# A change to a kernel

A Trainium2 kernel in raw Bass. Each change is traced through the code before it is run; then its result is given, and at the end why.

## The inputs

From the reference program:

~~~python
kernel_name = 'mk_gps_d1_gnn_r8_08c565'
~~~

The reference program's inputs, by name, type and shape:

~~~text
x: float32 [6250, 256]
src: int32 [100000]
dst: int32 [100000]
edge_attr_64: float32 [100000, 64]
node_vec1: float32 [6250, 1]
L0_gnn_W_self: float32 [256, 256]
L0_gnn_W_func: float32 [256, 256]
L0_gnn_W_att: float32 [1, 576]
L0_mix_Wq: float32 [256, 256]
L0_mix_bq: float32 [256]
L0_mix_Wk: float32 [256, 256]
L0_mix_bk: float32 [256]
L0_mix_Wv: float32 [256, 256]
L0_mix_bv: float32 [256]
L0_mix_Wo: float32 [256, 256]
L0_mix_bo: float32 [256]
L0_mix_W1: float32 [256, 1024]
L0_mix_b1: float32 [1024]
L0_mix_W2: float32 [1024, 256]
L0_mix_b2: float32 [256]
L0_mix_ln1_g: float32 [256]
L0_mix_ln1_b: float32 [256]
L0_mix_ln2_g: float32 [256]
L0_mix_ln2_b: float32 [256]
L0_ffn_router_w1: float32 [256, 128]
L0_ffn_router_b1: float32 [128]
L0_ffn_router_w2: float32 [128, 6]
L0_ffn_router_b2: float32 [6]
L0_ffn_expert_w1: float32 [6, 256, 256]
L0_ffn_expert_b1: float32 [6, 256]
L0_ffn_expert_w2: float32 [6, 256, 256]
L0_ffn_expert_b2: float32 [6, 256]
L0_ffn_expert_w3: float32 [6, 256, 256]
L0_ffn_expert_b3: float32 [6, 256]
~~~

## The kernel

This version passes the check below. Parts that the changes do not touch are left out, as marked.

~~~python
from contextlib import ExitStack
import concourse.bass as bass
from concourse import mybir
F32 = mybir.dt.float32
I32 = mybir.dt.int32
U32 = mybir.dt.uint32
BF16 = mybir.dt.bfloat16
F32R = mybir.dt.float32r
ALU = mybir.AluOpType
ACT = mybir.ActivationFunctionType
AX = mybir.AxisListType
N, D = 6250, 256
E, ED = 100000, 64
R = 125
GROUP = 2 * R
GROUPS = N // GROUP
BLOCKS = N // R
LISTS = E // R
KEYS = 8
STEPS = 850
QS, CS = 85, 10
JH = CS // 2
LROW = CS * R
RUN = 17
# ... lines 25 to 35 stand in the diff
EXPERTS = 6
PART = 3
ZS = STEPS // GROUPS
AHEAD = 10
STOCK = 8
APART = 1e3
# ... lines 42 to 49 left out
PRODUCTS = [("blocks", 0, 0), ("blocks", 0, 1)] + [(kind, g, j) for i in range(1, GROUPS + 1) for kind, g, j in
            [("func", i - 1, 0), ("func", i - 1, 1), ("kv", i - 1, 0), ("kv", i - 1, 1)]
            + ([("index", i - 8, 0)] if 8 <= i < 12 else [])] + [("spread", k, h) for k in range(PART) for h in range(2)]
SLOT = {p: n for n, p in enumerate(PRODUCTS)}
READ_BY = {"func": "scored", "kv": "p1_phi", "index": "a_done", "blocks": "spread"}
# ... lines 55 to 63 left out
T = 128
# ... lines 65 to 71 left out
TILES = tuple((2 * GROUP * n + EXPERTS * (T - 1)) // T for n in PARTS)
# ... lines 73 to 75 left out
PART_OF = [k for k, n in enumerate(PARTS) for _ in range(n)]
TPART = [k for k, n in enumerate(TILES) for _ in range(n)]
# ... lines 78 to 88 left out
def freed(eng, sem, count):
    if not (isinstance(count, int) and count <= 0):
        eng.wait_ge(sem, count)
def repeated(eng, n, body, first=0, peeled=1):
    for i in range(first, first + peeled):
        body(i)
    with eng.Fori(first + peeled, n) as i:
        body(i)
def build(nc, x, src, dst, attr, wselfT, wfuncT, wfunc, att_nodes, att_edge, wq, wk, wv, wo, w1, w2,
# ... lines 98 to 100 left out
    with ctx:
        def sb(name, shape, dt=F32, stack=ctx):
            return stack.enter_context(nc.sbuf_tensor(name, shape, dt))
        sems = {}
        def s(name):
            if name not in sems:
                sems[name] = ctx.enter_context(nc.semaphore(name))
            return sems[name]
        xn_rows = nc.dram_tensor("xn_rows", (N, D), F32).ap()
        xnT_d = nc.dram_tensor("xnT_d", (GROUPS, 128, 2 * GROUP), F32).ap()
# ... lines 111 to 120 left out
        sorted_d = [nc.dram_tensor(f"sorted_d{p}", (n * (GROUPS - 1) * 128, D), F32).ap() for p, n in enumerate(FILLS)]
        y_d = [nc.dram_tensor(f"y_d{p}", (T * n, D), F32).ap() for p, n in enumerate(TILES)]
# ... lines 123 to 125 left out
        ident = sb("ident", [128, 128])
# ... lines 127 to 141 left out
        b1_c = sb("b1_c", [128, FC])
# ... lines 143 to 178 left out
        before = sb("before", [TABLES, 1])
        gates = sb("gates", [RUNS, TABLES + 2 + 3, RUN])
# ... lines 181 to 194 left out
        xn_in, xnT_in = w(0, [R, 2, D]), w(1, [128, 2, GROUP])
        f_self = w(1, [R, 2, D])
        n_x = [w(4 + k, [R, 2, D]) for k in range(LN)]
        n_xT = [w(k, [128, 2, GROUP]) for k in (2, 3, 0, 1)]
# ... lines 199 to 208 left out
        m_q, m_e, m_r, m_n = w(2, [128, 2, GROUP]), w(3, [128, 2, GROUP]), w(4, [128, 2, GROUP]), w(5, [128, 2, GROUP])
        m_z, m_y, m_yb, m_yT = w(6, [R, 2, D]), w(7, [R, 2, D]), w(8, [R, 2, D]), w(9, [128, 2, GROUP])
        m_h = w(10, [128, FC, GROUP], 4)
        m_z2, m_o = w(14, [R, 2, D]), w(15, [R, 2, D])
        c_x1, c_xT = [w(8, [R, 2, D]), w(9, [R, 2, D])], [w(10, [128, 2, GROUP]), w(11, [128, 2, GROUP])]
        c_rh = [w(12, [128, 2 * GROUP])[:, k * GROUP:(k + 1) * GROUP] for k in range(2)]
# ... lines 215 to 262 left out
        wo_s = sb("wo_s", [128, 2, D], stack=place)
        w1_s = sb("w1_s", [128, 2, FF], stack=place)
        w2_s = sb("w2_s", [128, FC, D], stack=place)
        kvbd = sb("kvbd", [128, 2, 128], stack=place)
        ksbd = sb("ksbd", [128, 2, 128], stack=place)
# ... lines 268 to 289 left out
        bank = [ctx.enter_context(nc.psum_tensor(f"bank{i}", [128, 512], F32)) for i in range(8)]
        def pt(b):
            return bank[b][:, 0:2 * GROUP].rearrange("p (c n) -> p c n", c=2)
        def pr_(b):
            return bank[b][0:R, :].rearrange("p (j n) -> p j n", j=2)
        def ph(b):
            return bank[b][:, :].rearrange("p (c n) -> p c n", c=2)
# ... lines 297 to 304 left out
            b = blocks_of_part(p - 1)
            z, m = k - TILE0[p] - BACK, TILES[p] - BACK
            return [] if z < 0 else [b[a] for a in range(z * len(b) // m, (z + 1) * len(b) // m)]
        def last_blocks():
            return blocks_of_part(len(PARTS) - 1)
        assert all(TILES[p] - BACK >= 2 * PARTS[p - 1] for p in range(1, len(PARTS)))
# ... lines 311 to 320 stand in the diff
        def _(sp):
            def load(sem, dst_, src_):
                sp.dma_start(dst_, src_).then_inc(s(sem), 16)
            def load_rows(sem, dst_, src_):
                for a, b in ((0, SPLIT), (SPLIT, R)):
                    sp.dma_start(dst_[a:b], src_[a:b]).then_inc(s(sem), 16)
            with nc.allow_non_contiguous_dma(reason="one index of each pair of edge tiles"):
# ... lines 328 to 362 left out
            def mix_weights(k):
                if k < 6:
                    load("w2_in", rv[:, k, :], rowvecs[k:k + 1, :].to_broadcast([R, D]))
                else:
                    to, src_ = ((wq_s[:], cols(wq)), (wo_s[:], cols(wo)), (w1_s[:], cols(w1)), (w2_s[:], cols(w2)),
                                (bv_bc[:], bkv[:, D:2 * D].to_broadcast([128, D])), (bq_c[:], bq), (b1_c[:], b1),
# ... lines 369 to 402 left out
            def relative_in(k):
                freed(sp, s("k_pe"), scored(k - 1, "s2"))
# ... lines 405 to 419 left out
            sp.wait_ge(s("kv_done"), 1)
# ... lines 421 to 436 left out
            fill_v = [t.rearrange("(g a p) d -> g p a d", a=FILLS[p], p=128) for p, t in enumerate(sorted_d)]
# ... lines 438 to 445 left out
            for i in range(GROUPS):
# ... lines 447 to 455 left out
                if i < GROUPS - 1:
                    run_in(2 * i + 3)
                    relative_in(2 * i + 3)
                    for p, n in enumerate(FILLS):
# ... lines 460 to 466 left out
            sp.wait_ge(s("m_q"), GROUPS)
# ... lines 468 to 515 left out
        def _(pool):
# ... lines 517 to 524 left out
            own.did(pool.memset(ident[:], 0.0))
            own.did(pool.memset(bmask[:], 1.0))
            own.settle()
            pool.affine_select(out=ident[:], in_=ident[:], compare_op=ALU.not_equal, fill=1.0, base=0,
# ... lines 529 to 590 left out
        def _(pe):
            def mm(o, l, r, first, last_, **kw):
                return pe.matmul(o, l, r, start=first, stop=last_, **kw)
            pe.wait_ge(s("tab_v"), 1)
            pe.wait_ge(s("consts"), 4)
            for c in range(CS):
                for k in range(KEYS):
                    last = mm(bank[1][0:QS, c:c + 1], below[:, k, c::CS], ones_p[0:LISTS // KEYS, 0:1], k == 0, k == KEYS - 1)
            last.then_inc(s("tab_ps"), 1)
            pe.wait_ge(s("w_in"), 16 * LOADS_EARLY)
            for c in range(2):
                for o in range(2):
                    last = mm(bank[0][:, 2 * c:2 * c + 2], wfunc_s[:, o, c * 128:(c + 1) * 128],
# ... lines 604 to 609 left out
            def its_bank(kind, g, j):
                return bank[ROTATION[SLOT[kind, g, j] % len(ROTATION)]]
            def bank_read(kind, g, j):
                n = SLOT[kind, g, j] - len(ROTATION)
                if n >= 0:
                    was, g0, j0 = PRODUCTS[n]
                    pe.wait_ge(s(READ_BY[was]), g0 + 1 if was == "index" else 2 * g0 + j0 + 1)
            def transposes(g):
                pe.wait_ge(s("normed"), g + 1)
                freed(pe, s("columns"), g)
                for c in range(2):
                    for j in range(2):
                        last = pe.transpose(pt(2)[:, c, j * R:(j + 1) * R], n_x[g % LN][:, j, c * 128:(c + 1) * 128],
                                            ident[0:R, 0:R])
                last.then_inc(s("turned"), 1)
            def func(g, j):
                pe.wait_ge(s("columns"), g + 1)
                bank_read("func", g, j)
                for c in range(2):
                    last = mm(its_bank("func", g, j)[0:R, 0:D + 2], n_xT[g % XB][:, c, j * R:(j + 1) * R], wfuncT_s[:, c, :],
                              c == 0, c == 1)
                last.then_inc(s("func"), 1)
            def kv_part(g, j):
                bank_read("kv", g, j)
                to = its_bank("kv", g, j)
                for c in range(2):
                    mm(to[0:R, :], n_xT[g % XB][:, c, j * R:(j + 1) * R], wkv_s[:, c, :], c == 0, False,
                       skip_group_check=True)
                last = mm(to[0:R, 0:D], ones_p[0:PART, 0:R], bk_p[:, PART, :], False, True, skip_group_check=True)
                last.then_inc(s("p1_kv"), 1)
            def kv_sum(g, j):
                pe.wait_ge(s("p1_phi"), 2 * g + j + 1)
                pe.wait_ge(s("p1_v"), 2 * g + j + 1)
                for c in range(2):
                    last = mm(bank[7][:, c * 129:(c + 1) * 129], p_phi[g % PB][:, j, c * 128:(c + 1) * 128],
                              p_v[g % PB][j][:, c, :], False, False, skip_group_check=True)
                last.then_inc(s("p1_sum"), 1)
            def index_columns(a):
                pe.wait_ge(s("l_done"), a // 2 + 1)
                bank_read("index", a, 0)
                for j in range(JH):
                    k = JH * (a % 2) + j
                    last = pe.transpose(its_bank("index", a, 0)[0:R, j * QS:(j + 1) * QS], (src_f, rel_l)[a // 2][:, k * R:(k + 1) * R],
                                        ident[0:QS, 0:QS])
                last.then_inc(s("a_ps"), 1)
            pe.wait_ge(s("v_ones"), 2 * PB + FB + 3)
            mm(bank[7][:, 0:258], zeros[:, 0:128], zeros[:, 0:258], True, False, skip_group_check=True)
            for i in range(GROUPS + 3):
# ... lines 658 to 666 left out
                if i == GROUPS + 2:
                    pe.wait_ge(s("scored"), 2 * GROUPS)
                    pe.transpose(bank[2][0:BLOCKS, 0:R], sc[:], ident[0:R, 0:R]).then_inc(s("look_ps"), 1)
# ... lines 670 to 672 left out
                if i == 0:
                    pe.wait_ge(s("tab_v"), 5)
                    for c in range(CS):
                        last = pe.transpose(its_bank("blocks", 0, c // JH)[0:BLOCKS, c % JH * QS:(c % JH + 1) * QS], blocks_oh[:, c, :],
                                            ident[0:QS, 0:QS])
                    last.then_inc(s("tab_ps"), 1)
            mm(bank[7][:, 0:258], zeros[:, 0:128], zeros[:, 0:258], False, True,
               skip_group_check=True).then_inc(s("kv_done"), 1)
            pe.wait_ge(s("spread"), 2)
            pe.wait_ge(s("s2_parts"), PART)
            for k in range(PART):
                for h in range(2):
                    bank_read("spread", k, h)
                    last = mm(its_bank("spread", k, h)[0:R, 0:JH * QS], s2_b[:, k, 0:R], spread[:, h * JH * QS:(h + 1) * JH * QS],
# ... lines 687 to 690 left out
            def queries(g):
                pe.wait_ge(s("m_xnT"), 16 * (g + 1))
                freed(pe, s("l_self"), g)
                for o in range(2):
                    for c in range(2):
                        last = mm(pt(0)[:, o, :], wq_s[:, c, o * 128:(o + 1) * 128], xnT_in[:, c, :], c == 0, c == 1)
                last.then_inc(s("m_q"), 1)
            def self_part(g):
                pe.wait_ge(s("m_qread"), 2 * (g + 1))
                pe.wait_ge(s("m_min"), 2 * (g + 1))
                for j in range(2):
                    for c in range(2):
                        last = mm(pr_(0)[:, j, :], xnT_in[:, c, j * R:(j + 1) * R], wself_s[:, c, :], c == 0, c == 1)
# ... lines 704 to 715 stand in the diff
                for j in range(2):
                    for c in range(2):
                        last = mm(pr_(1)[:, j, :], m_e[:, c, j * R:(j + 1) * R], wo_s[:, c, :], c == 0, c == 1)
# ... lines 719 to 735 stand in the diff
                    pe.wait_ge(s("m_hread"), g * 8 + 8)
                if j == 0 and h == 0:
                    freed(pe, s("m_z2"), g)
                for f in range(h * FC // 2, (h + 1) * FC // 2):
                    last = mm(pr_(7)[:, j, :], m_h[:, f, j * R:(j + 1) * R], w2_s[:, f, :], f == 0, f == FC - 1)
                if h == 1:
                    last.then_inc(s("m_d"), 1)
            def look_up(k):
                pe.wait_ge(s("k_dve"), scored(k, "oh"))
                for z in range(RUN):
                    q, c = divmod(RUN * k + z, CS)
                    last = mm(k_look[:, PART * z:PART * (z + 1)], rel_oh[0:R, z * R:z * R + 128], s2_p[:, c * QS + q, :], True, True)
                last.then_inc(s("k_pe"), 1)
            def turn_scores(k):
                pe.wait_ge(s("k_dve"), scored(k, "u1"))
                pe.transpose(k_turn, k_u[:], ident[0:R, 0:R]).then_inc(s("k_pe"), 1)
            def ends(k):
                pe.wait_ge(s("k_dve"), scored(k, "sb"))
                mm(k_ends[:, 0:RUN], k_b[:, 0:1], ident[0:RUN, 0:RUN], True, True)
                mm(k_ends[:, RUN:2 * RUN], k_b[:, R - 1:R], ident[0:RUN, 0:RUN], True, True).then_inc(s("k_pe"), 1)
            def carried(k):
                pe.wait_ge(s("k_dve"), scored(k, "row"))
                mm(k_col, k_rows[0:1, 0, :], ones_row[:, 0:1], True, True)
                mm(k_moved, ones_row[:, 0:R], k_rows[0:1, 2, :], True, True).then_inc(s("k_pe"), 1)
            def turn_back(k):
# ... lines 761 to 779 stand in the diff
                freed(pe, s("summed"), n - 1)
                mm(bank[3 + n % 2][0:R, 0:D + 1], onehot[:, n % AHEAD, :], ring[:, n % RING, 0:D + 1], True, True).then_inc(s("stepped"), 1)
            def steps(i, z0, z1):
                for z in range(z0, z1):
                    step(i * ZS + z)
            def body(i, more=True):
                steps(i, 0, 1)
                if more:
                    queries(i + 1)
# ... lines 789 to 792 left out
                if more:
                    attention(i + 1)
# ... lines 795 to 804 left out
                steps(i, 18, 20)
                down(i, 1, 0)
                steps(i, 20, 22)
                down(i, 1, 1)
                steps(i, 22, 30)
                if more:
# ... lines 811 to 820 stand in the diff
            for n in range(-LEAD, 0):
                scores(n)
            for i in range(GROUPS):
                body(i, i < GROUPS - 1)
            def residual(g):
                k = g % CBUF
# ... lines 827 to 829 left out
                mm(to, ident[0:R, 0:R], c_xn[k], True, False)
                pe.wait_ge(s("c_have"), 2 * g + 2)
                mm(to, ident[0:R, 0:R], c_self[k], False, True).then_inc(s("c_gnn"), 1)
            def norm_turn(g):
                pe.wait_ge(s("normed"), GROUPS + 2 * (g + 1))
                freed(pe, s("c_xT"), g)
                for c in range(2):
                    for j in range(2):
                        last = pe.transpose(pt(1)[:, c, j * R:(j + 1) * R],
                                            accv[:, 2 * g + j, c * 128:(c + 1) * 128], ident[0:R, 0:R])
                last.then_inc(s("c_T1"), 1)
            def router(g):
                pe.wait_ge(s("c_xT"), g + 1)
                freed(pe, s("c_lg"), g - 1)
                for c in range(2):
                    last = mm(bank[3 + 4 * (g % 2)][:, 0:GROUP], rw1_s[:, c, :], c_xT[g % 2][:, c, :], c == 0, c == 1)
                last.then_inc(s("c_rh_ps"), 1)
            def logits(g):
                pe.wait_ge(s("c_rh"), g + 1)
                for j in range(2):
                    last = mm(bank[3 + 4 * (g % 2)][0:R, 256 + 8 * j:256 + 8 * j + EXPERTS],
                              c_rh[g % 2][:, j * R:(j + 1) * R], rw2_s[:], True, True)
                last.then_inc(s("c_lg_ps"), 1)
            def ranks(p):
# ... lines 854 to 856 left out
                to = bank[RANKS_IN[p]]
                mm(to[0:R, 280:280 + n], tri, r_m[:, 0:n], True, False)
                mm(to[0:R, 280:280 + n], ones, r_cum[:, 0:n], False, True)
                mm(to[0:R, 272:272 + EXPERTS], ones, r_e[:, 0, :], True, True).then_inc(s("r_ps"), 1)
# ... lines 861 to 873 left out
            def choose(k):
                p = TPART[k]
                if p not in experts:
                    pe.wait_ge(s("slots"), p + 1)
                    _, experts[p] = nc.values_load_multi_w_load_instructions(
                        te_i[:, p * EPACK:(p + 1) * EPACK], engines=[mybir.EngineType.PE], min_val=0, max_val=(1 << 24) - 1,
                        skip_runtime_bounds_check_because="seven counts of five comparisons each, packed by route_slots")
                z = k - TILE0[p]
                return bass.ds(((experts[p][z % EPACK] >> (3 * (z // EPACK))) & 7).with_bounds(min_val=0, max_val=EXPERTS - 1), 1)
            def tile_turn(k):
                pe.wait_ge(s(f"third_in{k % 3}"), 16 * (2 * AIN[k % 3] + k // 3 + 1))
                freed(pe, s("g_xT"), k)
                for c in range(2):
                    for j in range(JT):
                        last = pe.transpose(ph(0)[:, c, j * 128:(j + 1) * 128], g_x[k % 3][:, j, c * 128:(c + 1) * 128],
                                            ident[:])
                last.then_inc(s("g_T"), 1)
            def layer1(k):
# ... lines 892 to 894 left out
                for o in range(2):
                    for c in range(2):
                        last = mm(ph(2 + k % 2)[:, o, 0:T], g_w1[k % 2][:, c, o * 128:(o + 1) * 128],
                                  g_xT[k % 2][:, c, 0:T], c == 0, c == 1)
                last.then_inc(s("g_h1"), 1)
            def layer2(k):
# ... lines 901 to 903 left out
                for o in range(2):
                    for c in range(2):
                        last = mm(ph(4 + k % 2)[:, o, 0:T], g_w2[k % 2][:, c, o * 128:(o + 1) * 128],
                                  g_h1[k % 2][:, c, 0:T], c == 0, c == 1)
                last.then_inc(s("g_h2"), 1)
            def layer3(k):
# ... lines 910 to 912 left out
                for j in range(JT):
                    for c in range(2):
                        last = mm(ph(6 + k % 2)[:, j, :], g_h2[k % 2][:, c, j * 128:(j + 1) * 128],
# ... lines 916 to 934 left out
        def _(act):
            def ln_rstd(g, var_ready, ln_done, rstd_done, v, l, r):
                act.wait_ge(s(var_ready), 2 * g + 2)
                act.activation(l[:], v[:, :, 1], ACT.Ln, bias=eps_c[:]).then_inc(s(ln_done), 1)
# ... lines 939 to 941 left out
            def n_rstd(g):
                m, l, r = (mv, lnv, rstd) if g % 2 == 0 else (mv2, lnv2, rstd2)
                act.wait_ge(s("var"), 2 * g + 2)
                act.activation(l[:], m[:, :, 1], ACT.Ln, bias=eps_c[:]).then_inc(s("ln"), 1)
# ... lines 946 to 948 left out
            def n_columns(g):
# ... lines 950 to 952 left out
                act.activation(n_xT[g % XB], pt(2), ACT.Copy).then_inc(s("columns"), 1)
            def func_copy(g, j):
# ... lines 955 to 957 left out
                of = bank[ROTATION[SLOT["func", g, j] % len(ROTATION)]]
                act.activation(f_s[g % FB][:, j, 0:D], of[0:R, 0:D], ACT.Copy).then_inc(s("f_done"), 1)
                act.activation(f_s[g % FB][:, j, D + 1:D + 2], of[0:R, D:D + 1], ACT.Copy).then_inc(s("f_done"), 1)
                act.activation(sc[:, 2 * g + j:2 * g + j + 1], of[0:R, D + 1:D + 2], ACT.Copy).then_inc(s("scored"), 1)
# ... lines 962 to 965 left out
            def kv_parts(g, j):
                act.wait_ge(s("p1_kv"), 2 * g + j + 1)
                kv = bank[ROTATION[SLOT["kv", g, j] % len(ROTATION)]][0:R, :]
# ... lines 969 to 971 left out
                act.activation(p_v[g % PB][j][:, :, 0:128], kv[:, D:2 * D].rearrange("p (c n) -> p c n", c=2),
                               ACT.Copy).then_inc(s("p1_v"), 1)
                act.wait_ge(s("p1_exp"), 4 * g + 2 * j + 1)
                act.activation(kv[:, 0:D], kv[:, 0:D], ACT.Relu).then_inc(s("p1_exp"), 1)
            act.wait_ge(s("v_ones"), 2 * PB + FB + 3)
            for i in range(GROUPS + 3):
# ... lines 978 to 987 left out
                if i == 1:
                    act.wait_ge(s("tab_ps"), 3)
                    for h in range(2):
                        act.activation(spread[:, h * JH * QS:(h + 1) * JH * QS],
                                       bank[ROTATION[SLOT["blocks", 0, h]]][0:BLOCKS, 0:JH * QS], ACT.Copy).then_inc(s("spread"), 1)
            act.wait_ge(s("look_ps"), 2)
            for k in range(PART):
                for h in range(2):
                    act.activation(s2_p[:, h * JH * QS:(h + 1) * JH * QS, k],
                                   bank[ROTATION[SLOT["spread", k, h] % len(ROTATION)]][0:R, 0:JH * QS],
                                   ACT.Copy).then_inc(s("s2_spread"), 1)
            def m_queries(g):
                act.wait_ge(s("m_min"), 2 * (g + 1))
                freed(act, s("m_o_ps"), g)
                act.activation(m_e, m_q, ACT.Exp).then_inc(s("m_exp"), 1)
                freed(act, s("m_phi"), g)
                for o in range(2):
                    act.activation(m_r[:, o], pt(0)[:, o], ACT.Relu, bias=bq_c[:, o:o + 1]).then_inc(s("m_qread"), 1)
            def m_norm(g):
                ln_rstd(GROUPS + g, "var", "ln", "rstd", mv, lnv, rstd)
# ... lines 1008 to 1018 stand in the diff
            def distances(n):
                freed(act, s("stepped"), n - AHEAD + 1)
                act.activation(onehot[:, n % AHEAD, :], iota_r[:], ACT.Abs, bias=a_rel_v[:, n:n + 1], scale=-1.0).then_inc(s("far"), 1)
            def shares(n):
                k, z = divmod(n, RUN)
                if z == 0:
                    act.wait_ge(s("k_dve"), scored(k, "ap"))
                act.wait_ge(s("far"), n + 1)
                one = onehot[:, n % AHEAD, :]
                act.activation(one, one, ACT.Exp, bias=a_p[:, k % 2, z:z + 1], scale=-APART).then_inc(s("onehot"), 1)
            def rescale(k):
                act.wait_ge(s("k_dve"), scored(k, "cm"))
# ... lines 1031 to 1039 stand in the diff
                    distances(n + STOCK + 1)
                if 0 <= n + STOCK < STEPS:
                    shares(n + STOCK)
            def selections(i, z0, z1):
                for z in range(z0, z1):
                    select(i * ZS + z)
# ... lines 1046 to 1064 left out
            def self_copy(i):
                act.wait_ge(s("l_self_ps"), i + 1)
                freed(act, s("self_out"), 32 * i)
                act.activation(l_self, pr_(0), ACT.Copy).then_inc(s("l_self"), 1)
# ... lines 1069 to 1071 left out
            def clear(a, b):
                return act.activation(acc[:, a:b], zeros[0:R, 0:1].to_broadcast([R, b - a]), ACT.Copy).then_inc(s("cleared"), 1)
            m_norm(0)
            act.wait_ge(s("kv_done"), 1)
# ... lines 1076 to 1082 left out
            for n in range(-LEAD, 0):
# ... lines 1084 to 1086 left out
            def have_self(g):
# ... lines 1088 to 1090 left out
                for j in range(2):
                    act.activation(c_self[k][:, j], c_self[k][:, j], ACT.Copy,
                                   scale=have[:, 2 * g + j:2 * g + j + 1]).then_inc(s("c_have"), 1)
            def row_rstd(g):
                act.wait_ge(s("var"), 4 * GROUPS + 2 * g + 2)
                act.activation(lnv_b[:, 2 * g:2 * g + 2], mv_b[:, 2 * g:2 * g + 2, 1], ACT.Ln, bias=eps_c[:]).then_inc(s("ln"), 1)
# ... lines 1097 to 1099 left out
            def norm_copy(g):
                act.wait_ge(s("c_T1"), g + 1)
                freed(act, s("c_rh_ps"), g - 1)
                act.activation(c_xT[g % 2], pt(1), ACT.Copy).then_inc(s("c_xT"), 1)
            def router_relu(g):
                act.wait_ge(s("c_rh_ps"), g + 1)
                freed(act, s("c_lg_ps"), g - 1)
                act.activation(c_rh[g % 2], bank[3 + 4 * (g % 2)][:, 0:GROUP], ACT.Relu,
                               bias=rb1_c[:]).then_inc(s("c_rh"), 1)
# ... lines 1109 to 1130 left out
            def turned(k):
                act.wait_ge(s("g_T"), k + 1)
                freed(act, s("g_h1"), k - 1)
                act.activation(g_xT[k % 2][:, :, 0:T], ph(0)[:, :, 0:T], ACT.Copy).then_inc(s("g_xT"), 1)
            def relu1(k):
# ... lines 1136 to 1138 left out
                for o in range(2):
                    ins = act.activation(g_h1[k % 2][:, o, 0:T], ph(2 + k % 2)[:, o, 0:T], ACT.Relu,
                                         bias=eb_c[:, 0, e, o:o + 1].rearrange("p a b -> p (a b)"))
                ins.then_inc(s("g_relu1"), 1)
            def relu2(k):
# ... lines 1144 to 1146 left out
                for o in range(2):
                    ins = act.activation(g_h2[k % 2][:, o, 0:T], ph(4 + k % 2)[:, o, 0:T], ACT.Relu,
                                         bias=eb_c[:, 1, e, o:o + 1].rearrange("p a b -> p (a b)"))
                ins.then_inc(s("g_relu2"), 1)
            chosen = {}
            def act_expert(k):
                p = TPART[k]
                if p not in chosen:
                    act.wait_ge(s("slots"), p + 1)
                    _, chosen[p] = nc.values_load_multi_w_load_instructions(
                        te_i[:, p * EPACK:(p + 1) * EPACK], engines=[mybir.EngineType.Activation], min_val=0, max_val=(1 << 24) - 1,
                        skip_runtime_bounds_check_because="seven counts of five comparisons each, packed by route_slots")
# ... lines 1159 to 1173 left out
        def _(v):
# ... lines 1175 to 1186 left out
            def p1_norm(g):
# ... lines 1188 to 1190 left out
                for j in range(2):
                    ins = v.tensor_scalar(n_x[g % LN][:, j], n_x[g % LN][:, j], m[:, j, 0:1], r[:, j:j + 1], ALU.subtract,
                                          ALU.mult)
# ... lines 1194 to 1196 left out
            t.did(v.tensor_scalar(keys[:, 0, :], dlast[:], -float((R - 1) // 2), 1.0 / R, ALU.add, ALU.mult))
# ... lines 1198 to 1210 left out
            t.did(v.tensor_scalar(tabs[:, 1, :], bank[1][0:QS, 0:CS], float(LISTS - 1), None, ALU.min))
# ... lines 1212 to 1216 left out
            t.did(v.tensor_scalar(tabs[:, 4, :], tabs[:, 2, :], float(R), None, ALU.mult))
# ... lines 1218 to 1221 left out
            v.tensor_copy(wfuncT_s[:, :, D:D + 2], bank[0][:, 0:4].rearrange("p (c k) -> p c k", c=2)).then_inc(s("tab_v"), 1)
# ... lines 1223 to 1243 left out
            def p1_edges(c):
                h = c % ATTRS
                v.wait_ge(s(f"third_in{h}"), 32 * (c // ATTRS + 1))
                v.tensor_tensor(attr_s[:, h], attr_s[:, h], awe[:, None, :].to_broadcast([R, CHUNK, ED]),
                                ALU.mult).then_inc(s("attr_mul"), 1)
# ... lines 1249 to 1251 left out
            def kv_phi(g):
                for j in range(2):
                    v.wait_ge(s("p1_exp"), 4 * g + 2 * j + 2)
                    freed(v, s("p1_sum"), 2 * (g - PB) + j + 1)
                    v.scalar_tensor_tensor(p_phi[g % PB][:, j], p_exp[:, j], 1.0, bank[ROTATION[SLOT["kv", g, j] % len(ROTATION)]][0:R, 0:D], ALU.min,
# ... lines 1257 to 1270 left out
            def index_columns(a):
# ... lines 1272 to 1274 left out
                v.tensor_copy(to[:, :, j0:j0 + JH].rearrange("p q j -> p j q"),
                              bank[ROTATION[SLOT["index", a, 0] % len(ROTATION)]][0:R, 0:JH * QS].rearrange("p (j q) -> p j q", q=QS)).then_inc(s("a_done"), 1)
            def segment_starts():
# ... lines 1278 to 1280 left out
                t.did(v.tensor_scalar(reset[:, 1:LROW], reset[:, 1:LROW], -BIG, None, ALU.mult))
# ... lines 1282 to 1289 left out
            def carry_gates():
                v.wait_ge(s("pre_in"), 32)
                first, end, lst, rel, end0, lst0 = (gates[:, k, :] for k in range(TABLES + 2))
                run_on, carry, where = (gates[:, TABLES + 2 + k, :] for k in range(3))
                t.did(v.tensor_tensor(carry, first, end0, ALU.is_equal))
                t.did(v.tensor_tensor(run_on, lst, lst0, ALU.not_equal))
                t.settle()
                t.did(v.tensor_tensor(carry, carry, run_on, ALU.mult))
                t.did(v.tensor_tensor(first, first, end, ALU.is_equal))
                t.settle()
                t.did(v.tensor_tensor(first, first, carry, ALU.mult))
                t.did(v.scalar_tensor_tensor(where, rel, 1.0, carry, ALU.add, ALU.mult))
                t.settle()
                v.tensor_scalar(where, where, -1.0, None, ALU.add).then_inc(s("gates"), 1)
                v.tensor_scalar(carry, carry, BIG, -BIG, ALU.mult, ALU.add).then_inc(s("gates"), 1)
                v.tensor_scalar(run_on, first, BIG, -BIG, ALU.mult, ALU.add).then_inc(s("gates"), 1)
            def pack_blocks():
# ... lines 1307 to 1312 left out
                t.did(v.scalar_tensor_tensor(to, each[:, :, PACK:2 * PACK], 64.0, each[:, :, 0:PACK], ALU.mult, ALU.add))
                t.settle()
                t.did(v.scalar_tensor_tensor(to, each[:, :, 2 * PACK:3 * PACK], 4096.0, to, ALU.mult, ALU.add))
                t.settle()
                n = ZS - 3 * PACK
                t.did(v.scalar_tensor_tensor(to[:, :, 0:n], each[:, :, 3 * PACK:ZS], 262144.0, to[:, :, 0:n], ALU.mult, ALU.add))
# ... lines 1319 to 1363 left out
            t.did(v.tensor_copy(s2_c[:, 0, :], bank[2][0:BLOCKS, 0:R]))
# ... lines 1365 to 1368 left out
            v.wait_ge(s("kv_done"), 1)
            v.wait_ge(s("w2_in"), 16 * LOADS_MIX)
            v.wait_ge(s("consts"), CONSTS)
            for c in range(2):
                t.did(v.scalar_tensor_tensor(kvbd[:, c, :], bv_bc[:, c * 128:(c + 1) * 128],
                                             bank[7][:, c * 129 + 128:c * 129 + 129],
                                             bank[7][:, c * 129:c * 129 + 128], ALU.mult, ALU.add))
            t.settle()
            for c in range(2):
                v.tensor_tensor(kvbd[:, c, :], kvbd[:, c, :], bmask[:], ALU.mult).then_inc(s("kvbd"), 1)
                v.tensor_scalar(ksbd[:, c, :], bmask[:], bank[7][:, c * 129 + 128:c * 129 + 129], None,
                                ALU.mult).then_inc(s("kvbd"), 1)
            v.wait_ge(s("w2_in"), 16 * LOADS_MIX)
            for c in range(2):
                v.tensor_tensor(wself_s[:, c, c * 128:(c + 1) * 128], wself_s[:, c, c * 128:(c + 1) * 128], ident[:],
                                ALU.subtract).then_inc(s("wself"), 1)
            def blocks_of(i):
                _, values = nc.values_load_multi_w_load_instructions(
                    blk_pk[:, bass.ds(i * PACK, PACK)], engines=[mybir.EngineType.DVE], min_val=0, max_val=(1 << 24) - 1,
                    skip_runtime_bounds_check_because="four numbers below 64 each, packed by pack_blocks")
# ... lines 1389 to 1396 left out
            def scaled(own, z, mv_, rstd_, j):
                own.did(v.tensor_scalar(z[:, j], z[:, j], mv_[:, j, 0:1], rstd_[:, j:j + 1], ALU.subtract, ALU.mult))
            def by_row(z, to, k, op):
                return v.tensor_tensor(to, z, rv[:, k:k + 1, :].to_broadcast([R, 2, D]), op)
            def m_clip(g):
                v.wait_ge(s("m_q"), g + 1)
                freed(v, s("m_exp"), g)
                for o in range(2):
                    v.tensor_scalar(m_q[:, o], pt(0)[:, o], bq_c[:, o:o + 1], 0.0, ALU.add,
                                    ALU.min).then_inc(s("m_min"), 1)
            def m_sum(g):
# ... lines 1408 to 1410 left out
                v.tensor_tensor(m_n, m_e, m_r, ALU.add).then_inc(s("m_phi"), 1)
            def m_den(g):
                own = Own(v, s("ma_own"), 3, g)
                v.wait_ge(s("m_nd"), g + 1)
                own.did(v.tensor_scalar(m_q, pt(1), 1e-6, None, ALU.add))
                return own
            def m_inverse(own, o):
                if o == 0:
                    own.settle()
                own.did(v.reciprocal(m_q[:, o], m_q[:, o]))
            def m_quotient(own, g):
# ... lines 1422 to 1428 stand in the diff
                m_inverse(own, 1)
                m_quotient(own, g)
            def m_biased(g):
                v.wait_ge(s("m_xn"), 32 * (g + 1))
                freed(v, s("m_T"), g)
                by_row(xn_in, m_z, 0, ALU.add).then_inc(s("m_xb"), 1)
            def m_residual(g):
                v.wait_ge(s("m_xb"), g + 1)
                v.wait_ge(s("m_o_ps"), g + 1)
                v.tensor_tensor(m_z, pr_(1), m_z, ALU.add).then_inc(s("m_z"), 1)
            def m_spread(g, own, j):
                v.wait_ge(s("m_z"), g + 1)
                spread_of(own, m_z, st, j)
            def m_scaled(g, own, j):
                v.wait_ge(s("rstd"), GROUPS + g + 1)
                scaled(own, m_z, mv, rstd, j)
            def m_gained(own):
                own.settle()
                own.did(by_row(m_z, m_z, 1, ALU.mult))
            def m_normed(own):
                own.settle()
                own.end()
                by_row(m_z, m_y, 2, ALU.add).then_inc(s("m_y"), 1)
# ... lines 1452 to 1460 left out
            def m_keep(g):
                v.wait_ge(s("m_y"), g + 1)
                freed(v, s("m_z2"), g)
                by_row(m_y, m_yb, 3, ALU.add).then_inc(s("m_yb"), 1)
# ... lines 1465 to 1475 left out
            def m_gained2(own):
                own.settle()
                own.did(by_row(m_z2, m_z2, 4, ALU.mult))
# ... lines 1479 to 1485 left out
            def m_last(g, own):
                v.wait_ge(s("m_affine"), g + 1)
                own.settle()
                own.end()
                v.tensor_tensor(m_o, m_o, m_x, ALU.add).then_inc(s("m_out"), 1)
            def second_half(g):
# ... lines 1492 to 1499 stand in the diff
            m_affine(0)
            m_keep(0)
            v.memset(zrow, 0.0).then_inc(s("zrow"), 1)
            def one_hot(k):
                v.wait_ge(s("rel_in"), 16 * (k + 1))
                v.tensor_scalar(rel_oh[:], rel_oh[:], iota_p[:], None, ALU.is_equal).then_inc(s("k_dve"), 1)
            def of_target(k):
                v.wait_ge(s("k_pe"), scored(k, "s2"))
                v.tensor_reduce(k_u[:], k_look[0:R].rearrange("p (z k) -> p z k", k=PART), AX.X, ALU.add).then_inc(s("k_dve"), 1)
            def of_source(k):
                v.wait_ge(s("k_dve"), scored(k, "u0"))
                v.wait_ge(s(f"rows_in{k % 3}"), 16 * RUN * (k // 3 + 1))
                v.tensor_tensor(k_u[:], k_u[:], ring[:, RUN * (k % 3):RUN * (k % 3 + 1), D + 1], ALU.add).then_inc(s("k_dve"), 1)
            def of_edge(k):
                v.wait_ge(s("k_pe"), scored(k, "ut"))
                v.wait_ge(s(f"run_in{k % 2}"), 64 * (k // 2 + 1))
                v.tensor_tensor(k_e[:], k_turn, rowt[:, k % 2, 1, 0:R], ALU.add).then_inc(s("k_dve"), 1)
            def leaky(k):
                v.wait_ge(s("k_dve"), scored(k, "t"))
                v.scalar_tensor_tensor(k_e[:], k_e[:], 0.01, k_e[:], ALU.mult, ALU.max).then_inc(s("k_dve"), 1)
            def forward(k):
                v.wait_ge(s("k_dve"), scored(k, "le"))
                v.tensor_tensor_scan(k_f[:], rowt[:, k % 2, 0, 0:R], k_e[:], -BIG, ALU.add, ALU.max).then_inc(s("k_dve"), 1)
            def backward(k):
                v.wait_ge(s("k_dve"), scored(k, "sf"))
                v.tensor_tensor_scan(k_b[:, ::-1], rowt[:, k % 2, 0, R:0:-1], k_f[:, ::-1], -BIG, ALU.add, ALU.max).then_inc(s("k_dve"), 1)
            def running(k):
                v.wait_ge(s("k_pe"), scored(k, "fl"))
                here, was = k_m[:, k % 2, :], k_m[:, (k + 1) % 2, :]
                if k:
                    v.tensor_copy(here[:, 0:1], was[:, RUN:RUN + 1]).then_inc(s("k_dve"), 1)
                else:
                    v.memset(here[:, 0:1], -BIG).then_inc(s("k_dve"), 1)
                v.tensor_tensor_scan(here[:, 1:], ctab[:, k % 2, 0, :], k_ends[:, RUN:2 * RUN], was[:, RUN:RUN + 1] if k else -BIG,
                                     ALU.add, ALU.max).then_inc(s("k_dve"), 1)
            def carries(k):
                v.wait_ge(s("k_dve"), scored(k, "run"))
                was = k_m[:, k % 2, 0:RUN]
                v.tensor_tensor(k_rows[:, 0, :], was, ctab[:, k % 2, 1, :], ALU.add).then_inc(s("k_dve"), 1)
                v.tensor_tensor(k_rows[:, 1, :], k_ends[:, 0:RUN], was, ALU.max).then_inc(s("k_dve"), 1)
                v.wait_ge(s("k_dve"), scored(k, "max"))
                v.tensor_tensor(k_rows[:, 2, :], k_rows[:, 1, :], was, ALU.subtract).then_inc(s("k_dve"), 1)
            def moved(k):
                v.wait_ge(s("k_pe"), scored(k, "col"))
                v.tensor_copy(k_mi[:], k_col).then_inc(s("k_dve"), 1)
                freed(v, s("k_corr"), k)
                v.scalar_tensor_tensor(k_cm[:], frel[:, k % 2, :], iota_p[0:R], k_moved, ALU.is_equal, ALU.mult).then_inc(s("k_dve"), 1)
            def whole_max(k):
                v.wait_ge(s("k_dve"), scored(k, "mi"))
                v.tensor_tensor_scan(k_f[:], rowt[:, k % 2, 0, 0:R], k_b[:], k_mi[:], ALU.add, ALU.max).then_inc(s("k_dve"), 1)
            def below_max(k):
                v.wait_ge(s("k_dve"), scored(k, "f2"))
                v.tensor_tensor(k_e[:], k_e[:], k_f[:], ALU.subtract).then_inc(s("k_dve"), 1)
            def kept(k):
                v.wait_ge(s("k_pe"), scored(k, "pt"))
# ... lines 1555 to 1587 stand in the diff
                    k, y = divmod(n, RUN)
                    scores(n)
                    if y == 0:
                        v.wait_ge(s("k_corr"), k + 1)
                    v.wait_ge(s("stepped"), n + 1)
                    freed(v, s("summed"), n)
                    to = accv[:, bass.ds(at[z], 1), :].rearrange("p b n -> p (b n)")
                    v.scalar_tensor_tensor(to, to, corr[:, k % 2, y:y + 1], bank[3 + n % 2][0:R, 0:D + 1], ALU.mult,
# ... lines 1596 to 1677 left out
            for n in range(-LEAD, 0):
# ... lines 1679 to 1699 left out
            def rows(g):
# ... lines 1701 to 1704 left out
                for j in range(2):
                    v.scalar_tensor_tensor(c_x1[k][:, j], accv[:, 2 * g + j, 0:D], rden[:, 2 * g + j:2 * g + j + 1],
                                           pr_(2 + 2 * k)[:, j], ALU.mult, ALU.add).then_inc(s("c_r"), 1)
# ... lines 1708 to 1717 left out
            def norm(g):
                k = g % 2
                v.wait_ge(s("rstd"), 2 * GROUPS + g + 1)
                for j in range(2):
                    b = 2 * g + j
                    v.tensor_scalar(accv[:, b, 0:D], c_x1[k][:, j], mv_b[:, b, 0:1], rstd_b[:, b:b + 1], ALU.subtract,
                                    ALU.mult).then_inc(s("normed"), 1)
            def keep_logits(g):
# ... lines 1726 to 1728 left out
                v.tensor_tensor(lg_b[:, 2 * g:2 * g + 2, :],
                                bank[3 + 4 * (g % 2)][0:R, 256:272].rearrange("p (j n) -> p j n", j=2)[:, :, 0:EXPERTS],
# ... lines 1731 to 1739 left out
            def row(p, k):
# ... lines 1741 to 1743 left out
            def route_scores(p):
                v.wait_ge(s("c_lg"), GROUP0[p] + PARTS[p])
                o.did(v.tensor_reduce(row(p, 0), blocks_in(p, lg_b), AX.X, ALU.max))
                o.settle()
                v.tensor_tensor(wide(p, r_pr), blocks_in(p, lg_b), along(p, 0), ALU.subtract).then_inc(s("r_dve"), 1)
            def route_shares(p):
                pr = wide(p, r_pr)
                v.wait_ge(s("r_act"), 2 * p + 1)
                o.did(v.tensor_reduce(row(p, 1), pr, AX.X, ALU.add))
                o.settle()
                o.did(v.reciprocal(row(p, 1), row(p, 1)))
                o.settle()
                o.did(v.tensor_tensor(pr, pr, along(p, 1), ALU.mult))
                o.settle()
            def route_best(p, k):
                oh, pr = wide(p, r_oh[k]), wide(p, r_pr)
                o.did(v.tensor_reduce(row(p, k), pr, AX.X, ALU.max))
                o.settle()
                o.did(v.tensor_tensor(oh, pr, along(p, k), ALU.is_equal))
                o.settle()
                o.did(v.tensor_tensor(oh, oh, each(p, six), ALU.mult))
                o.settle()
                o.did(v.tensor_reduce(row(p, 2), oh, AX.X, ALU.min))
                o.settle()
                o.did(v.tensor_tensor(oh, each(p, six), along(p, 2), ALU.is_equal))
# ... lines 1769 to 1772 left out
                else:
                    v.tensor_tensor(row(p, 3), row(p, 1), row(p, 0), ALU.subtract).then_inc(s("r_dve"), 1)
# ... lines 1775 to 1912 left out
def lay_out(i):
# ... lines 1914 to 1916 left out
    col = lambda b: c(b.reshape(-1, 128).T)
# ... lines 1918 to 1942 left out
~~~

## The check

Each version is built for the chip and then run in the instruction-level simulator with its race detector on. The run must end, and the outputs must be finite and agree with the reference within bounds. A version can fail by a data race, a semaphore race, a deadlock, NaN or inf, wrong values, a read of memory that it has not written, or a refusal by the build. The simulator fills memory that was never written with NaN and refuses most reads of bytes that still belong to an earlier tile.

## Change 1, to the kernel above

~~~diff
--- before.py
+++ after.py
@@ -25,11 +25,15 @@
 RUNS = STEPS // RUN
 RING = 3 * RUN
 ROW = D + 2
-LEAD = 24
+LEAD = 31
 RIN = [(RUNS + 2 - k) // 3 for k in range(3)] + [0]
 TABLES = 4
-BY_DVE = ("oh", "u0", "u1", "t", "le", "sf", "sb", "start", "run", "min", "max", "row", "mi", "cm", "f2", "p", "ap")
-BY_PE = ("s2", "ut", "fl", "col", "pt")
+BY_DVE = dict(oh=0, u0=3, u1=3, t=6, le=6, sf=7, sb=8, start=11, run=11, min=12, max=12, row=12, mi=15, cm=15, f2=16, p=17, ap=20)
+BY_PE = dict(s2=2, ut=5, fl=10, col=14, pt=19)
+CORR = 18
+ORDER = {by: {w: n + 1 for n, w in enumerate(sorted(((k, what) for k in range(RUNS) for what in at),
+                                                    key=lambda w: (RUN * w[0] + at[w[1]], w[0], list(at).index(w[1]))))}
+         for by, at in (("dve", BY_DVE), ("pe", BY_PE))}
 FF = 1024
 FC = FF // 128
 HEAD = 32
@@ -311,10 +315,10 @@
         block = ctx.enter_context(nc.Block())
         LOADS_EARLY, LOADS_MIX, LOADS_LATE, CONSTS = 7, 20, 3 * EXPERTS, 14
         def scored(k, what):
-            return k * (17 if what in BY_DVE else 5) + (BY_DVE.index(what) if what in BY_DVE else BY_PE.index(what)) + 1
-        def stage_of(n):
-            return divmod(n + LEAD, RUN)
-        chain = bank[6]
+            return ORDER["dve" if what in BY_DVE else "pe"][k, what] if k >= 0 else 0
+        def runs_at(n):
+            return [(k, n + LEAD - RUN * k) for k in range(max(0, (n + LEAD) // RUN - 1), min(RUNS, (n + LEAD) // RUN + 1))]
+        chain = bank[2]
         k_look, k_far, k_moved = chain[:, 0:PART * RUN], chain[0:R, 64:64 + RUN], chain[0:R, 96:96 + RUN]
         k_turn, k_ends, k_col = chain[0:RUN, 128:128 + R], chain[0:1, 256:256 + 2 * RUN], chain[0:RUN, 300:301]
         @block.sync
@@ -704,12 +708,9 @@
                 last.then_inc(s("l_self_ps"), 1)
             def attention(g):
                 pe.wait_ge(s("m_phi"), g + 1)
-                freed(pe, s("m_z"), g)
                 freed(pe, s("m_yT"), g)
                 for o in range(2):
-                    mm(pt(1)[:, o, :], ksbd[:, o, :], m_n[:, o, :], True, True)
-                for o in range(2):
-                    last = mm(pt(2)[:, o, :], kvbd[:, o, :], m_n[:, o, :], True, True)
+                    last = mm(pt(1)[:, o, :], ksbd[:, o, :], m_n[:, o, :], True, True)
                 last.then_inc(s("m_nd"), 1)
             def project(g):
                 pe.wait_ge(s("m_att"), g + 1)
@@ -719,17 +720,16 @@
                 last.then_inc(s("m_o_ps"), 1)
             def turn(g):
                 pe.wait_ge(s("m_y"), g + 1)
-                freed(pe, s("m_yT"), g)
                 for c in range(2):
                     for j in range(2):
-                        last = pe.transpose(pt(2)[:, c, j * R:(j + 1) * R], m_y[:, j, c * 128:(c + 1) * 128],
+                        last = pe.transpose(pt(1)[:, c, j * R:(j + 1) * R], m_y[:, j, c * 128:(c + 1) * 128],
                                             ident[0:R, 0:R])
                 last.then_inc(s("m_T"), 1)
             def hidden(g, f):
                 pe.wait_ge(s("m_yT"), g + 1)
-                freed(pe, s("m_hread"), g * 8 + f)
+                freed(pe, s("m_hread"), g * 8 + f - 1)
                 for c in range(2):
-                    last = mm(bank[5][:, 0:GROUP], w1_s[:, c, f * 128:(f + 1) * 128], m_yT[:, c, :], c == 0, c == 1)
+                    last = mm(bank[5 + f % 2][:, 0:GROUP], w1_s[:, c, f * 128:(f + 1) * 128], m_yT[:, c, :], c == 0, c == 1)
                 last.then_inc(s("m_h"), 1)
             def down(g, j, h):
                 if h == 0:
@@ -761,19 +761,10 @@
                 pe.wait_ge(s("k_dve"), scored(k, "p"))
                 pe.transpose(k_far, k_e[:], ident[0:RUN, 0:RUN]).then_inc(s("k_pe"), 1)
             def scores(n):
-                k, at = stage_of(n)
-                if k >= RUNS:
-                    return
-                if at == 1:
-                    look_up(k)
-                if at == 3:
-                    turn_scores(k)
-                if at == 7:
-                    ends(k)
-                if at == 10:
-                    carried(k)
-                if at == 14:
-                    turn_back(k)
+                for k, at in runs_at(n):
+                    for what, do in (("s2", look_up), ("ut", turn_scores), ("fl", ends), ("col", carried), ("pt", turn_back)):
+                        if at == BY_PE[what]:
+                            do(k)
             def step(n):
                 scores(n)
                 pe.wait_ge(s("onehot"), n + 1)
@@ -811,10 +802,18 @@
                     turn(i + 1)
                 steps(i, 30, ZS)
             pe.wait_ge(s("w2_in"), 16 * LOADS_MIX)
+            queries(0)
             pe.wait_ge(s("kvbd"), 4)
+            for c in range(2):
+                last = pe.transpose(bank[7][:, c * 128:(c + 1) * 128], kvbd[:, c, :], ident[:])
+            last.then_inc(s("kv_done"), 1)
+            attention(0)
+            pe.wait_ge(s("kvbd"), 5)
+            for c in range(2):
+                last = mm(bank[7][:, c * D:(c + 1) * D], kvbd[:, c, :], wo_s[:, c, :], True, True)
+            last.then_inc(s("kv_done"), 1)
             pe.wait_ge(s("wself"), 2)
-            queries(0)
-            attention(0)
+            pe.wait_ge(s("kvbd"), 6)
             project(0)
             self_part(0)
             turn(0)
@@ -1008,11 +1007,11 @@
             def m_turn(g):
                 act.wait_ge(s("m_T"), g + 1)
                 freed(act, s("m_h"), g * 8)
-                act.activation(m_yT, pt(2), ACT.Copy).then_inc(s("m_yT"), 1)
+                act.activation(m_yT, pt(1), ACT.Copy).then_inc(s("m_yT"), 1)
             def m_hidden(g, f):
                 act.wait_ge(s("m_h"), g * 8 + f + 1)
                 freed(act, s("m_d"), 2 * g)
-                act.activation(m_h[:, f], bank[5][:, 0:GROUP], ACT.Relu, bias=b1_c[:, f:f + 1]).then_inc(s("m_hread"), 1)
+                act.activation(m_h[:, f], bank[5 + f % 2][:, 0:GROUP], ACT.Relu, bias=b1_c[:, f:f + 1]).then_inc(s("m_hread"), 1)
             def m_norm2(g):
                 ln_rstd(g, "m_var2", "m_ln2", "m_rstd2", mv2, lnv2, rstd2)
             a_rel_v = a_rel[:].rearrange("p q c -> p (q c)")
@@ -1031,9 +1030,9 @@
                 freed(act, s("summed"), RUN * (k - 1))
                 act.activation(corr[:, k % 2, :], k_cm[:], ACT.Exp, scale=-1.0).then_inc(s("k_corr"), 1)
             def select(n):
-                k, at = stage_of(n)
-                if k < RUNS and at == 12:
-                    rescale(k)
+                for k, at in runs_at(n):
+                    if at == CORR:
+                        rescale(k)
                 if n == -STOCK:
                     distances(0)
                 if 0 <= n + STOCK and n + STOCK + 1 < STEPS:
@@ -1422,7 +1421,7 @@
                 own.settle()
                 own.end()
                 freed(v, s("m_o_ps"), g)
-                v.tensor_tensor(m_e, pt(2), m_q, ALU.mult).then_inc(s("m_att"), 1)
+                v.tensor_tensor(m_e, m_n, m_q, ALU.mult).then_inc(s("m_att"), 1)
             def m_attention(g):
                 own = m_den(g)
                 m_inverse(own, 0)
@@ -1492,8 +1491,12 @@
                 own = Own(v, s("mc_own"), 6, g)
                 own.k = 2
                 return own
+            v.wait_ge(s("kv_done"), 2)
+            v.tensor_copy(kvbd[:], bank[7][:, 0:2 * 128].rearrange("p (c n) -> p c n", c=2)).then_inc(s("kvbd"), 1)
             m_clip(0)
             m_sum(0)
+            v.wait_ge(s("kv_done"), 3)
+            v.tensor_copy(wo_s[:], bank[7][:, :].rearrange("p (c n) -> p c n", c=2)).then_inc(s("kvbd"), 1)
             m_attention(0)
             m_biased(0)
             m_residual(0)
@@ -1555,33 +1558,31 @@
                 freed(v, s("onehot"), RUN * (k - 1))
                 v.tensor_scalar(a_p[:, k % 2, :], k_far, LEAST, None, ALU.max).then_inc(s("k_dve"), 1)
             def scores(n):
-                k, at = stage_of(n)
-                if k >= RUNS:
-                    return
-                if at == 0:
-                    one_hot(k)
-                if at == 2:
-                    of_target(k)
-                    of_source(k)
-                if at == 4:
-                    of_edge(k)
-                    leaky(k)
-                if at == 5:
-                    forward(k)
-                if at == 6:
-                    backward(k)
-                if at == 8:
-                    running(k)
-                if at == 9:
-                    carries(k)
-                if at == 11:
-                    moved(k)
-                if at == 12:
-                    whole_max(k)
-                if at == 13:
-                    below_max(k)
-                if at == 15:
-                    kept(k)
+                for k, at in runs_at(n):
+                    if at == BY_DVE["oh"]:
+                        one_hot(k)
+                    if at == BY_DVE["u0"]:
+                        of_target(k)
+                        of_source(k)
+                    if at == BY_DVE["t"]:
+                        of_edge(k)
+                        leaky(k)
+                    if at == BY_DVE["sf"]:
+                        forward(k)
+                    if at == BY_DVE["sb"]:
+                        backward(k)
+                    if at == BY_DVE["run"]:
+                        running(k)
+                    if at == BY_DVE["row"]:
+                        carries(k)
+                    if at == BY_DVE["mi"]:
+                        moved(k)
+                    if at == BY_DVE["f2"]:
+                        whole_max(k)
+                    if at == BY_DVE["p"]:
+                        below_max(k)
+                    if at == BY_DVE["ap"]:
+                        kept(k)
             def steps(i, at, z0, z1):
                 for z in range(z0, z1):
                     n = i * ZS + z
~~~

### Trace

1. Hunks in order.
   - Constants: `LEAD` 24→31, dicts `BY_DVE`/`BY_PE`, `CORR`, `ORDER`.
   - `scored` and `runs_at`: semaphore targets for `k_dve`/`k_pe`. `chain` moves from bank 6 to bank 2.
   - `attention`: numerator matmul into `pt(2)` and `freed(m_z)` removed.
   - `turn`: `pt(2)`→`pt(1)`, one `freed` removed. `hidden`: banks 5 and 6 alternate.
   - PE `scores`: loops over two runs.
   - PE prologue: transposes of `kvbd` and a `kvbd @ wo` product in bank 7; `kv_done` to 3, `kvbd` to 6.
   - ACT: `m_turn`, `m_hidden` banks; `select` uses `CORR`.
   - DVE: `m_quotient` multiplies `m_n`; two copies out of bank 7; `scores` loops over runs.

2. Is the algebra kept? `kvbd` was block diagonal, masked by `bmask`, and the denominator comes from `ksbd`, the same mask. The denominator is constant across a head block, so dividing before or after the block product is the same. Transposed `kvbd` as stationary operand gives `kvbd @ wo_s[:, c]`, copied into `wo_s`; `project` then applies it to `m_n * m_q`. The values agree.

3. Prologue counts. PE: `queries(0)`, wait `kvbd`≥4, transposes, `kv_done` 2, `attention(0)` (needs `m_phi` 1). DVE: waits `kv_done` 2, copies (`kvbd` 5), `m_clip(0)`, `m_sum(0)` (`m_phi` 1), waits `kv_done` 3. PE after `attention(0)` sees `kvbd` 5, writes 512 columns of bank 7, `kv_done` 3; DVE copies to `wo_s`, `kvbd` 6; PE waits 6 before `project(0)`. No cycle. Bank 7 write follows the `kvbd` 4 reads, and the second write follows the copy. `down(0, ...)` into bank 7 comes after `kvbd` 6.

4. `queries(0)` now precedes the `kvbd` wait and writes bank 0. Could an ACT read of a "spread" product there be open? The `kvbd` wait never covered ACT's `s2_spread` copies; lines 687 to 690, where such a wait would sit, are left out. Nothing printed shows a fault here.

5. Bank 1 now carries denominators, projection and `m_y` transposes. `turn(g)` waits `m_y` g+1, which DVE reaches after `m_residual` read `pr_(1)`. `attention(g)` waits `m_yT` g, so ACT has copied the last transposes, and that count also implies `m_z` g. `project(g)` waits `m_att`, after `m_den` read `pt(1)`. Closed.

6. `hidden`: at f=0 of group g the wait is 8g-1, so f=6 of g-1 was read; at f=1 the wait is 8g, so f=7 was read; at f=5 it is 8g+4, so f=3 was read. `down` waits 8g+8. Banks 5 and 6 are safe.

7. `ORDER`: the key is (17k+at, k, list index). DVE issues by t=n+31, then k ascending, then the printed function order: at 3 u0,u1; at 6 t,le; at 11 start,run; at 12 min,max,row; at 15 mi,cm. Counts match the emission. For PE at t=19: pt of run 0 is number 5, s2 of run 1 is number 6, matching `runs_at` ascending.

8. Overlap between runs: run k at 17..20 coincides with run k+1 at 0..3, which did not exist when the last stage was 15. SBUF: `k_e` of run k is last read by `turn_back` at 19; `of_edge(k+1)` writes it at 23, after `kept(k)`. `k_u` and `rel_oh` are clear. `a_p` and `corr` slots: `rescale(k)` runs at n=17k-13 and needs `summed` 17(k-1), reached by then; `shares` wants ap at n=17k-8, set at 17k-11. Ring slots: u1 at n=17k-28, while the slot frees after step 17k-35; no cycle from the printed lines, though the gather code is left out.

9. Bank 2, does any PE write meet a DVE read? At offset 19 PE runs `turn_back(k)` (`k_far`, columns 64:81) and straight after it `look_up(k+1)` (`k_look`, columns 0:51, 17 matmuls), both in bank 2 and on shared partitions. At offset 20 DVE runs `kept(k)`: `v.wait_ge(s("k_pe"), scored(k, "pt"))`, then `v.tensor_scalar(a_p[:, k % 2, :], k_far, ...)`.

10. In the main loop: DVE at step n waits `stepped` n+1 before it reaches `scores(n+1)`. That increment sits on PE's step matmul issued after `scores(n)`, and the Trainium skill's TensorE page says matmuls complete in program order. So `look_up(k+1)` has landed before `kept(k)` reads. Ordered there.

11. In the lead-in: PE runs `for n in range(-LEAD, 0): scores(n)` with no steps. With `LEAD` 31, t runs 0..30, so t=19 (n=-12) and t=20 (n=-11) both lie in it. PE at t=19: `turn_back(0)` increments `k_pe` to 5, then `look_up(1)` waits only for oh of run 1, which DVE issued at t=17 right after p of run 0. DVE at t=20: `kept(0)` waits `k_pe`≥5, not 6; its `freed` for onehot has count -17 and is skipped. So `kept(0)` reads bank 2 while PE writes 17 products into it.

12. Does anything else hold them apart? `look_up(1)` waits on oh, not ap; `kept(0)` waits on pt, not s2. The body of DVE's lead-in loop is partly left out, but no step exists then whose `stepped` could be awaited. The Trainium skill's PSUM page states that a TensorE write and a VectorE read of one bank and quadrant collide even at disjoint columns, raising `PSUM_COLLISION`. The old schedule finished a run at 15 and began the next at 17, with PE's write two stages on.

13. Later pairs: `ut(k+1)` at 22 waits u1, after `kept(k)` in DVE order; `ends`, `carried` wait on DVE results after the earlier reads. Only the `kept(0)`/`look_up(1)` pair is open.

14. Weighing: algebra, counts, banks 1, 5, 6 and 7 hold. The unordered pair in bank 2 during the lead-in occurs once, with tight timing that favours overlap. The forecast is a PSUM bank conflict reported as a data race; the left-out lines of the DVE lead-in leave some doubt.

Verdict before the run: it fails with a data race (chance of passing: 30 in 100).

### Result

The version failed with a data race.

~~~text
PsumBankConflict: PSUM bank conflict (core 0): PE WRITE(bank2) and the earlier DVE READ(bank2) both use PSUM bank 2, partitions 0-31, and nothing orders them: the earlier instruction is DVE instruction #401 and engine PE is only synchronized with DVE instructions through #400.
Prior Instruction I-29167 : DVE TensorScalarPtr wait:S[k_pe]>=5 out=[dt.float32@a_p_set:[[34, 125], [1, 17]]] in=[dt.float32@bank2_set+64:[[512, 125], [1, 17]], -30000] op0=AluOpType.max reverse0=False op1=AluOpType.bypass reverse1=False apply_transpose=False is_tensor_scalar_addr=False is_scalar_tensor_tensor=False is_tensor_tensor_scan=False negate_second_output=False  update:S[k_dve]++1
Current Instruction I-7141 :  PE Matmult wait:S[k_dve]>=17 out=[dt.float32@bank2_set:[[512, 128], [1, 3]]] in=[dt.bfloat16@s2_p_set+1788:[[2550, 125], [1, 3]], dt.bfloat16@rel_oh_set:[[2128, 125], [1, 128]]] start_tensor_calc=True stop_tensor_calc=True tile_size=(128, 128) tile_position=(0, 0) 
~~~

## Trying a fix

Step 11 found this fault: DVE's read at `k_pe` 5 is `kept(0)`, PE's write at `k_dve` 17 is `look_up(1)`. Target 17 is `oh` of run 1, while `ap` of run 0 is 18. A repair needs target 18 and, to avoid a main-loop cycle, `s2` at stage 3.

~~~diff
--- before.py
+++ after.py
@@ -29,6 +29,6 @@
 RIN = [(RUNS + 2 - k) // 3 for k in range(3)] + [0]
 TABLES = 4
-BY_DVE = dict(oh=0, u0=3, u1=3, t=6, le=6, sf=7, sb=8, start=11, run=11, min=12, max=12, row=12, mi=15, cm=15, f2=16, p=17, ap=20)
-BY_PE = dict(s2=2, ut=5, fl=10, col=14, pt=19)
+BY_DVE = dict(oh=0, u0=4, u1=4, t=6, le=6, sf=7, sb=8, start=11, run=11, min=12, max=12, row=12, mi=15, cm=15, f2=16, p=17, ap=20)
+BY_PE = dict(s2=3, ut=5, fl=10, col=14, pt=19)
 CORR = 18
 ORDER = {by: {w: n + 1 for n, w in enumerate(sorted(((k, what) for k in range(RUNS) for what in at),
@@ -742,5 +742,5 @@
                     last.then_inc(s("m_d"), 1)
             def look_up(k):
-                pe.wait_ge(s("k_dve"), scored(k, "oh"))
+                pe.wait_ge(s("k_dve"), max(scored(k, "oh"), scored(k - 1, "ap")))
                 for z in range(RUN):
                     q, c = divmod(RUN * k + z, CS)
~~~

For run 1 the wait becomes 18, so every first product follows the previous `kept`. At stage 20 PE waits only for DVE work before that step's `stepped` wait, while `pt` was issued at 19, so no cycle appears. `ORDER` keeps the same numbering. The remaining risk is a left-out loader that depends on the old stage of `s2` or `u1`, or a second conflict hidden by the first; a pass is more likely than not. Chance of passing: 73 in 100.

The patched version passed the check.

The run confirms that the pair in bank 2 is ordered; the patched version was not run on a chip. The patch cures the fault and gives up look-up stage 2. "A repair needs target 18" is too strong: by the printed lines `kept(0)` could wait for `k_pe` 6 instead. Moving `u0` and `u1` to 4 was not needed for the order, and no run tested a hunk alone. No other printed place needs mending.

## Why change 1 failed

The deciding rule is on the skill's PSUM page: a TensorE write and a VectorE read of one bank and quadrant may not overlap, even at disjoint columns. Before the change, `oh` of the next run followed `ap` on DVE, so the wait for `oh` in `look_up` covered the read. A chip has no interlock there, so an overlap harms it too; no run on a chip is shown here.

The trace in hindsight. Step 11 decided it. Step 9 found the pair and step 10 correctly limited it to the lead-in.

Step 12 is false in "began the next at 17, with PE's write two stages on". The old `look_up` stood at stage 1, so it came at 18, one after 17 and three after `kept` at 15. The protection was a semaphore wait, not this distance.

The result settles the doubt over the left-out DVE lead-in lines: nothing there ordered the pair. Steps 4, 8 and 12 rested partly on left-out lines.

To carry over. When a software pipeline is lengthened so that two runs overlap in one PSUM bank, check for each pair of accesses by two engines in the new overlap that a chain of waits puts one after the other: the write may wait for a semaphore value that comes after the other run's read, as in the patched version, or the read may wait for the write. Check the lead-in separately, where the per-step waits are absent.
